# A change to a kernel

A Trainium2 kernel in Tile. Each change is traced through the code before it is run; then its result is given, and at the end why.

## The inputs

From the reference program:

~~~python
kernel_name = 'mk_gnn_ffn_d4_gnn_r16_832aa2'
~~~

The reference program's inputs, by name, type and shape:

~~~text
x: float32 [3125, 256]
src: int32 [50000]
dst: int32 [50000]
edge_type_16: int32 [50000]
edge_weight1: float32 [50000, 1]
L0_gnn_W1_l: float32 [256, 256]
L0_gnn_b1: float32 [256]
L0_gnn_W1_r: float32 [256, 256]
L0_gnn_W2_l: float32 [256, 256]
L0_gnn_b2: float32 [256]
L0_gnn_W2_r: float32 [256, 256]
L0_ffn_gamma: float32 [256]
L0_ffn_beta: float32 [256]
L0_ffn_Wr: float32 [256, 8]
L0_ffn_br: float32 [8]
L0_ffn_W1: float32 [8, 256, 512]
L0_ffn_b1: float32 [8, 512]
L0_ffn_W2: float32 [8, 512, 256]
L0_ffn_b2: float32 [8, 256]
L1_gnn_weight: float32 [8, 256, 256]
L1_gnn_w_comp: float32 [16, 8]
L1_gnn_h_bias: float32 [256]
L1_gnn_loop_weight: float32 [256, 256]
L1_ffn_gate_w: float32 [256, 8]
L1_ffn_gate_b: float32 [8]
L1_ffn_w1: float32 [8, 256, 1024]
L1_ffn_b1: float32 [8, 1024]
L1_ffn_w2: float32 [8, 1024, 256]
L1_ffn_b2: float32 [8, 256]
L2_gnn_W: float32 [256, 256]
L2_gnn_att: float32 [4, 128]
L2_ffn_Wg: float32 [256, 8]
L2_ffn_bg: float32 [8]
L2_ffn_W1: float32 [8, 256, 512]
L2_ffn_b1: float32 [8, 512]
L2_ffn_W2: float32 [8, 512, 256]
L2_ffn_b2: float32 [8, 256]
L3_gnn_W1: float32 [256, 256]
L3_gnn_al1: float32 [4, 64]
L3_gnn_ar1: float32 [4, 64]
L3_gnn_b1: float32 [256]
L3_gnn_W2: float32 [256, 256]
L3_gnn_al2: float32 [4, 64]
L3_gnn_ar2: float32 [4, 64]
L3_gnn_b2: float32 [256]
L3_ffn_sW1: float32 [256, 256]
L3_ffn_sb1: float32 [256]
L3_ffn_sW2: float32 [256, 128]
L3_ffn_sb2: float32 [128]
L3_ffn_sW3: float32 [128, 256]
L3_ffn_sb3: float32 [256]
L3_ffn_eW1: float32 [4, 256, 128]
L3_ffn_eb1: float32 [4, 128]
L3_ffn_eW2: float32 [4, 128, 64]
L3_ffn_eb2: float32 [4, 64]
L3_ffn_eW3: float32 [4, 64, 256]
L3_ffn_eb3: float32 [4, 256]
L3_ffn_gW: float32 [256, 4]
L3_ffn_gb: float32 [4]
~~~

## The kernel

This version passes the check below. Parts that the changes do not touch are left out, as marked.

~~~python
from contextlib import ExitStack, contextmanager, nullcontext
from itertools import chain
import concourse.bass as bass
import concourse.tile as tile
from concourse import mybir
from concourse.bass import IndirectOffsetOnAxis, ds
from concourse.masks import make_identity
from concourse._compat import with_exitstack
F32 = mybir.dt.float32
I32 = mybir.dt.int32
BF16 = mybir.dt.bfloat16
F16 = mybir.dt.float16
# ... lines 13 to 17 left out
P = 128
N = 3125
NT = 25
NP = NT * P
# ... lines 22 to 25 left out
GC = 4
# ... lines 27 to 29 left out
FG = -(-E // (GC * P))
CH = FG * GC
SG = 7
SC = SG * GC
NS = FG // SG
R = 16
NB = 8
HEADS = 4
HW = 65
# ... lines 39 to 49 left out
class Net:
    acc_tiles = NT
    def __init__(self, ctx, tc, ins, out, x):
        self.ctx, self.tc, self.nc, self.ins, self.out = ctx, tc, tc.nc, ins, out
        nc = self.nc
        self.keep = ctx.enter_context(tc.tile_pool(name="keep", bufs=1))
        self.scratch(ctx)
        self.banks(ctx)
        self.dram = ctx.enter_context(tc.tile_pool(name="dram", bufs=1, space=DRAM))
# ... lines 59 to 64 left out
        nc.gpsimd.iota(iota_i, pattern=[[1, P]], base=0, channel_multiplier=0)
# ... lines 66 to 68 left out
        nc.gpsimd.iota(iota_c, pattern=[[1, 1]], base=0, channel_multiplier=1)
        self.iota_col = keep.tile([P, 1], F32, name="iota_col")
        nc.vector.tensor_copy(self.iota_col, iota_c)
        self.tri = keep.tile([P, P], F32, name="tri")
        nc.vector.tensor_scalar(self.tri, self.iota_row, self.iota_col, None, op0=ALU.is_gt)
# ... lines 74 to 79 left out
        self.psum = ctx.enter_context(self.tc.tile_pool(name="psum", bufs=2, space=PSUM))
    def scratch(self, ctx):
        self.wts = ctx.enter_context(self.tc.tile_pool(name="wts", bufs=2))
        self.work = ctx.enter_context(self.tc.tile_pool(name="work", bufs=2))
# ... lines 84 to 102 left out
    def bank(self, tag="mm", bufs=4):
        return self.psum.tile([P, 512], F32, name=tag, tag=tag, bufs=bufs)
    def load_square(self, name, cols=D):
# ... lines 106 to 129 left out
        ps = self.bank("tr", 2)
# ... lines 131 to 135 left out
    def sort_edges(self):
# ... lines 137 to 143 left out
        with tc.tile_pool(name="sort", bufs=1) as sp:
# ... lines 145 to 159 left out
            nc.vector.tensor_scalar(ti, raw["dst"], 7, None, op0=ALU.logical_shift_right)
            nc.vector.tensor_copy(bk, ti)
            tl = sp.tile([EP, EF], I32, name="tl")
            nc.vector.tensor_scalar(tl, raw["dst"], P - 1, None, op0=ALU.bitwise_and)
# ... lines 164 to 172 left out
            on = sp.tile([EP, EF], F32, name="on")
# ... lines 174 to 189 left out
            gs = sp.tile([P, NT], I32, name="gs")
# ... lines 191 to 197 left out
            base = sp.tile([P, NT], F32, name="base")
# ... lines 199 to 257 left out
        oh = self.edge.tile([P, P], F32, name="oh", bufs=8)
# ... lines 259 to 266 left out
    def segment_sum(self, table, width, idx, acc, weighted=False):
# ... lines 268 to 281 left out
    def sage(self):
        nc, tc, work = self.nc, self.tc, self.work
        W = D + 1
        t1 = self.dram.tile([NP, W], F32, name="sage_t1")
        t2 = self.dram.tile([NP, W], F32, name="sage_t2")
        mv, rs = self.stats(self.x)
        with tc.tile_pool(name="sage", bufs=1) as pool, tc.tile_pool(name="edge0", bufs=2) as self.edge:
            acc = pool.tile([P, self.acc_tiles, W], F32, name="acc")
# ... lines 290 to 311 left out
                    mT = work.tile([P, 2, P], F32, name="mT", bufs=2)
# ... lines 313 to 330 left out
    def load_columns(self, name, chunks, size=P):
        nc = self.nc
        a = self.ins[name]
        rows = self.work.tile([chunks, size], F32, name="colrows", tag=f"colrows{size}", bufs=2)
        nc.sync.dma_start(out=rows, in_=bass.AP(tensor=a.tensor, offset=a.offset, ap=[[size, chunks], [1, size]]))
        ps = self.bank("tr", 2)
        nc.tensor.transpose(ps[:size, :chunks], rows, self.ident[:chunks, :chunks])
        cols = self.wts.tile([size, chunks], F32, name="cols", tag=f"cols{size}_{chunks}", bufs=2)
# ... lines 339 to 345 left out
        ps = self.bank()
# ... lines 347 to 355 left out
        nc, work = self.nc, self.work
        m = work.tile([P, NT], F32, name="m_" + tag, bufs=1)
        nc.vector.tensor_reduce(m, g, axis=AX.X, op=ALU.max)
        oh = work.tile([P, NT, ne], F32, name="oh_" + tag, tag=f"oh_{tag}{ne}", bufs=1)
# ... lines 360 to 366 left out
        nc.vector.tensor_reduce(top, oh, axis=AX.X, op=ALU.max)
# ... lines 368 to 417 left out
    def moe(self, layer):
        nc, tc = self.nc, self.tc
        pre = f"L{layer}_ffn_"
        first = layer == 0
        NE, H = 8, 512
# ... lines 423 to 487 left out
    def rgcn(self):
# ... lines 489 to 492 left out
        table = self.dram.tile([NP * R, D], F32, name="rel_table")
        wide = table.rearrange("(n r) d -> n (r d)", r=R)
        with tc.tile_pool(name="rel", bufs=1) as pool, tc.tile_pool(name="rel2", bufs=2) as pool2:
            comp = self.load_spread(pool, pre + "w_comp", R * NB)
            wf = pool.tile([P, 2, R * D], F32, name="wf")
            for b in range(NB):
                base = pool2.tile([P, 2, D], F32, name="basis", bufs=3)
# ... lines 500 to 522 left out
            acc = pool.tile([P, self.acc_tiles, D], F32, name="acc")
# ... lines 524 to 535 left out
    def switch(self):
        nc, tc, work = self.nc, self.tc, self.work
# ... lines 538 to 544 left out
        with tc.tile_pool(name="sw", bufs=1) as pool:
            zero = pool.tile([P, D], F32, name="zero")
            nc.vector.memset(zero, 0.0)
            top, low = (pool.tile([P, D], F32, name=n) for n in ("top", "low"))
# ... lines 549 to 552 left out
            with tc.tile_pool(name="swx", bufs=1) as xpool:
# ... lines 554 to 588 left out
                kept = work.tile([P, NT], F32, name="kept", bufs=1)
# ... lines 590 to 614 left out
            with tc.tile_pool(name="sw2", bufs=2) as pool2:
# ... lines 616 to 623 left out
                    rows = pool2.tile([P, CT, D], F32, name="rows")
# ... lines 625 to 660 left out
                for t in range(NT):
# ... lines 662 to 670 left out
                    ok = pool2.tile([P, D], I32, name="ok", bufs=2)
                    clean = pool2.tile([P, D], F32, name="clean", bufs=2)
                    nc.vector.memset(clean, 0.0)
                    nc.vector.tensor_tensor(ok[:r, :], yt[:r, :], yt[:r, :], op=ALU.is_equal)
# ... lines 675 to 678 left out
                    nc.vector.copy_predicated(clean[:r, :], ok[:r, :], low[:r, :])
# ... lines 680 to 694 left out
    def gat_table(self, wx, table, state, pool2):
        nc = self.nc
        W = HEADS * HW
        nc.gpsimd.memset(state, NEG)
        for t in range(NT):
            ps = self.bank()
            for k in range(2):
                nc.tensor.matmul(
                    ps[:, : W + HEADS], self.nT[:, k, t * P : (t + 1) * P], wx[:, k, :],
                    start=(k == 0), stop=(k == 1),
                )
            row = pool2.tile([P, W], F32, name="grow", bufs=3)
            nc.scalar.activation(row, ps[:, :W], AF.Copy)
            nc.vector.tensor_copy(state[:, t, :HEADS], ps[:, W : W + HEADS])
            nc.sync.dma_start(out=table[t * P : (t + 1) * P, :], in_=row)
    def gat_edges(self, table, state, acc):
        nc, H = self.nc, HEADS
        W = H * HW
# ... lines 713 to 715 left out
        for g in range(NG):
            b = self.bucket(g, uses)
            ga = self.edge.tile([P, GC, W], F32, name="ga", bufs=4)
            for j in range(GC):
                self.gather(ga[:, j, :], table, self.src_i, g * GC + j)
# ... lines 721 to 728 left out
            nc.vector.tensor_scalar(member, dT, self.iota_col, None, op0=ALU.is_equal)
            away = self.edge.tile([P, EG], F32, name="away", bufs=2)
            nc.scalar.activation(away, member, AF.Copy, scale=-NEG, bias=NEG)
            st = self.edge.tile([P, 5 * H], F32, name="st", bufs=3)
            nc.vector.tensor_copy(
                st[:, 2 * H : 4 * H].rearrange("p (o k) -> p o k", o=1), state[:, ds(b, 1), :]
# ... lines 735 to 746 left out
            nc.vector.tensor_copy(
                state[:, ds(b, 1), H:], st[:, 4 * H :].rearrange("p (o k) -> p o k", o=1)
# ... lines 749 to 776 left out
            for j in range(GC):
                oh = self.onehot(g * GC + j)
                nc.tensor.matmul(ps[:, :W], oh, ga[:, j, :], start=(j == 0), stop=(j == GC - 1))
            a = acc[:, ds(b, 1), :]
            a4 = a.rearrange("p o (h c) -> p (o h) c", h=H)
            nc.vector.tensor_mul(a4, a4, fade[:, :, None].to_broadcast([P, H, HW]))
            uses.append(nc.vector.tensor_add(a, a, ps[:, None, :W]).ins)
# ... lines 784 to 807 left out
    def gat2(self):
        nc, tc = self.nc, self.tc
        W = HEADS * HW
        table = self.dram.tile([NP, W], F32, name="gat_table2")
        self.normalize()
        with tc.tile_pool(name="gat", bufs=1) as pool, tc.tile_pool(name="gat_2", bufs=2) as pool2:
# ... lines 814 to 823 left out
            acc = pool.tile([P, NT, W], F32, name="acc")
            self.gat_table(wx, table, state, pool2)
            with tc.tile_pool(name="edge2", bufs=2) as self.edge:
                self.gat_edges(table, state, acc)
# ... lines 828 to 831 left out
    def gat3(self):
        nc, tc = self.nc, self.tc
        W = HEADS * HW
        self.normalize()
        with tc.tile_pool(name="gat", bufs=1) as pool, tc.tile_pool(name="gat_2", bufs=2) as pool2:
# ... lines 837 to 839 left out
            acc = pool.tile([P, NT, W], F32, name="acc")
            for layer in (1, 2):
                pre = "L3_gnn_"
                table = self.dram.tile([NP, W], F32, name=f"gat_table3_{layer}")
# ... lines 844 to 848 left out
                wx = self.gat_weights(pool, self.load_square(f"{pre}W{layer}"), al, ar)
                self.gat_table(wx, table, state, pool2)
                with tc.tile_pool(name="edge3", bufs=2) as self.edge:
                    self.gat_edges(table, state, acc)
# ... lines 853 to 866 left out
    def hidden(self, out, w, rhs, bias, m=P):
        nc = self.nc
        ps = self.bank()
        n = rhs[0].shape[-1]
        for k, (wk, rk) in enumerate(zip(w, rhs)):
# ... lines 872 to 874 left out
        nc, tc, work = self.nc, self.tc, self.work
# ... lines 876 to 946 left out
        )
        nc.sync.dma_start(out=self.out[full:, :], in_=self.x[:LAST, NT - 1, :])
def spread_node(edges):
    return N * (max(0, edges) / E) ** 2
def least_node(g):
    return int(max(0.0, spread_node(g * GC * P - FRONT - SLACK) - 0.01))
def most_node(g):
    return min(NP - 1, int(spread_node((g + 1) * GC * P - FRONT + SLACK) + 0.01))
def closed_before(g):
    return least_node(g) // P
def open_up_to(g):
    return most_node(g) // P + 1 if g >= 0 else 0
UP = range(FG)
DOWN = range(FG - 1, -1, -1)
CLOSES = {
# ... lines 962 to 979 stand in the diff
def window_of(g):
    for m, steep in STEEP.items():
        w = max(FULL // NB, int(steep * (g + 1) / FG + 2.0))
        if w <= MOST[m]:
            return m, w
RUNS = {m: [g for g in UP if window_of(g)[0] == m] for m in STEEP}
PART = 2
BEHIND = 4
PARTS = [
    (p * PART, gs) for p, gs in ((p, [g for g in UP if closed_before(g) // PART == p]) for p in range(NT)) if gs
]
TERMS = max(
    max(max(most_node(gs[-1]) + 1, t * P + max(window_of(g)[1] for g in gs)), (t + PART) * P) - t * P
    for t, gs in PARTS
)
# ... lines 995 to 1000 left out
class SortedNet(Net):
    acc_tiles = NT + 1
    def banks(self, ctx):
        self.psum = None
    def scratch(self, ctx):
        self.wts = self.work = None
    def bank(self, tag="mm", bufs=None):
        return self.psum.tile([P, 512], F32, name=tag, tag=tag, bufs=self.ring[tag])
# ... lines 1009 to 1024 left out
    def run(self):
        edges = {"mm": 4, "tr": 1, "wide": 1, "aux": 2}
        with self.tc.tile_pool(name="relidx", bufs=1) as self.typed:
            with self.tc.tile_pool(name="prep", bufs=1) as sp:
                with self.transposed(), self.stage(mm=3, tr=1, wide=1, aux=1, hub=2):
                    self.sage(sp)
            with self.relation_terms() as (build, made):
# ... lines 1032 to 1034 left out
                with self.tc.tile_pool(name="sw0", bufs=1) as pool:
                    kept = {0: self.switch_weights(pool, 0)}
# ... lines 1037 to 1039 left out
                    with self.tc.tile_pool(name="sw", bufs=2) as pool, self.stage():
                        self.switch_experts(pool, kept)
        with self.stage(mm=3, tr=2, wide=2, hub=1):
# ... lines 1043 to 1045 left out
        with self.stage(mm=2, tr=2, wide=1, aux=2, hub=1):
            self.gat3()
    def serve(self):
        for _ in range(2 if len(self.queue) < 2 else 4):
            if self.queue and next(self.queue[0], self) is self:
                self.queue.pop(0)
    def follow(self, active, made=()):
        for a in list(active):
            if next(a, active) is active:
                active.remove(a)
        for a in made:
            if next(a, active) is not active:
                active.append(a)
    def load_rows(self, pool, name, dtype, fill, engine):
        nc = self.nc
        rows = pool.tile([FG, GC * P], dtype, name="rows_" + name)
# ... lines 1062 to 1072 left out
    def saves(self, name, shape, dtype):
        self.saved.append((name, shape, dtype, self.dram.tile(shape, dtype, name=name + "_d")))
# ... lines 1075 to 1077 left out
    def restore(self, pool):
        for name, shape, dtype, kept in self.saved:
            tile_ = pool.tile(shape, dtype, name=name)
            self.nc.sync.dma_start(out=tile_, in_=kept)
# ... lines 1082 to 1084 left out
        ps = self.bank("wide")
# ... lines 1086 to 1092 left out
    def prepare(self, sp):
        nc, tc, keep = self.nc, self.tc, self.keep
        self.src_i = keep.tile([P, CH], I32, name="src_i")
# ... lines 1096 to 1098 left out
        self.gb = keep.tile([1, FG], I32, name="gb")
        self.gl = keep.tile([1, NS], I32, name="gl")
        self.low = keep.tile([P, FG], F32, name="low")
        self.high = keep.tile([P, FG], F32, name="high")
        self.opens = keep.tile([P, NS], F32, name="opens")
        rows = SC * HEADS
# ... lines 1105 to 1116 left out
        src, dst = list(
            zip(self.load_rows(sp, "src", I32, 0, nc.gpsimd), self.load_rows(sp, "dst", I32, -1, nc.gpsimd))
# ... lines 1119 to 1125 left out
        nc.vector.tensor_copy(dstf, dst)
        slot = sp.tile(shape, I32, name="slot")
        nc.vector.tensor_scalar(slot, dst, P - 1, None, op0=ALU.bitwise_and)
# ... lines 1129 to 1132 left out
        self.dstc = self.typed.tile([P, CH], F32, name="dstc")
        self.to_chunks(self.dstc, dstf)
        first = sp.tile([P, 4 * FG], F32, name="first", tag="square")
        nc.vector.memset(first, 0.0)
        low = sp.tile([FG, 4], F32, name="lowbits")
        lowi = sp.tile([FG, 6], I32, name="lowi")
        for k, e in enumerate((0, GC * P - 1)):
            edge, bits, tile_ = (lowi[:, 3 * k + i : 3 * k + i + 1] for i in range(3))
            nc.vector.tensor_scalar(edge, dst[:, e : e + 1], 0, None, op0=ALU.max)
            nc.vector.tensor_scalar(bits, edge, P - 1, None, op0=ALU.bitwise_and)
            nc.vector.tensor_scalar(tile_, edge, 7, None, op0=ALU.logical_shift_right)
            nc.vector.tensor_copy(low[:, 2 * k : 2 * k + 2], lowi[:, 3 * k + 1 : 3 * k + 3])
        for k in range(4):
            nc.vector.tensor_scalar(
                first[:FG, k * FG : (k + 1) * FG], self.ident[:FG, :FG], low[:, k : k + 1], None,
                op0=ALU.mult,
            )
        ps = self.bank("wide")
        nc.tensor.matmul(ps[:, : 4 * FG], self.ones, first, start=True, stop=True)
# ... lines 1152 to 1155 left out
        slots = ps[:, :FG]
        nc.vector.tensor_scalar(self.low, slots, self.iota_col, None, op0=ALU.is_le)
        nc.vector.tensor_scalar(self.high, slots, self.iota_col, None, op0=ALU.is_gt)
        ends = ps[:, 2 * FG : 3 * FG].rearrange("p (s k) -> p s k", k=SG)
        nc.vector.tensor_scalar(self.opens, ends[:, :, SG - 1], self.iota_col, None, op0=ALU.is_equal)
# ... lines 1161 to 1164 left out
    def gat_masks(self, sp):
# ... lines 1166 to 1168 left out
        rows = SC * HEADS
        shape = [FG, GC * P]
        loads = [
            self.load_rows(sp, name, dtype, 0, nc.vector) for name, dtype in (("edge_weight1", F32), ("edge_type_16", I32))
        ]
        for load in loads:
            next(load)
# ... lines 1176 to 1181 left out
        for _ in range(4):
            yield
        wgt, typ = (next(load) for load in loads)
# ... lines 1185 to 1191 left out
        at = sp.tile([P, NT, FG - GH], BF16, name="at")
        for t in range(NT):
            nc.vector.tensor_scalar(at[:, t, :], reach[:, GH:], float(t), None, op0=ALU.is_equal)
# ... lines 1195 to 1197 left out
        ci = sp.tile([rows, SC], I32, name="ci")
        nc.gpsimd.iota(ci, pattern=[[-HEADS, SC]], base=0, channel_multiplier=1)
# ... lines 1200 to 1211 left out
        nc.vector.tensor_scalar(
            self.head_of, self.iota_row[:rows, :HEADS], hd[:, 0:1], None, op0=ALU.is_equal
# ... lines 1214 to 1218 left out
        ends = []
        for k, e in enumerate((0, P - 1)):
            pick = sp.tile([P, HEADS], F32, name="pick", bufs=2)
            nc.vector.tensor_scalar(
                pick, self.iota_col.to_broadcast([P, HEADS]), float(e), None, op0=ALU.is_equal
            )
            ps = self.bank("wide")
            nc.tensor.matmul(ps[:HEADS, :CH], pick, self.dstc, start=True, stop=True)
            end = sp.tile([HEADS, CH], F32, name=f"end{k}")
            nc.vector.tensor_copy(end, ps[:HEADS, :CH])
            ends.append(end)
        yield
        within = sp.tile([HEADS, CH], F32, name="within")
        nc.vector.tensor_tensor(within, ends[0], ends[1], op=ALU.not_equal)
        apart = sp.tile([HEADS, CH + 1], F32, name="apart")
        nc.vector.memset(apart, 1.0)
        nc.vector.tensor_tensor(
            apart[:, 1:CH], ends[0][:, 1:], ends[1][:, : CH - 1], op=ALU.not_equal
# ... lines 1237 to 1247 left out
        H = NS // 2
# ... lines 1249 to 1275 left out
    def bucket(self, g, uses, tiles=None):
        tiles = self.gb if tiles is None else tiles
        with self.tc.issue_after(uses[-2]) if len(uses) > 1 else nullcontext():
            return self.nc.vector.value_load(tiles[0:1, g : g + 1], min_val=0, max_val=NT - 1)
    def onehots(self, g):
        oh = self.edge.tile([P, GC, P], F32, name="oh", bufs=3)
        return self.onehots_of(g, oh)
    def kept_onehots(self, g):
        oh = self.edge.tile([P, GC, P], F32, name="oh", bufs=3)
        self.nc.sync.dma_start(out=oh, in_=self.oh_d[g])
        return oh
    def onehots_of(self, g, oh):
        self.nc.vector.tensor_tensor(
            oh, self.iota_row[:, None, :].to_broadcast([P, GC, P]),
            self.dl[:, g * GC : (g + 1) * GC, None].to_broadcast([P, GC, P]), op=ALU.is_equal,
        )
        return oh
    def add_group(self, acc, b, g, ps, width):
        nc = self.nc
        for mask, t in ((self.low, b), (self.high, b + 1)):
            a = acc[:, ds(t, 1), :].rearrange("p o d -> p (o d)")
            last = nc.vector.scalar_tensor_tensor(
                a, ps[:, :width], mask[:, g : g + 1], a, op0=ALU.mult, op1=ALU.add
            )
        return last.ins
    def segment_sum(self, table, width, idx, acc, close, weighted=False, aside=None, order=DOWN, skip=0, kept=None):
        nc = self.nc
        uses, active, self.queue = [], [], []
        last = behind(skip) if skip else ()
        for g in order:
            if g < skip:
                continue
            b = self.bucket(g, uses)
            chunks = range(max(g * GC, FRONT // P), (g + 1) * GC)
            ga = self.edge.tile([P, GC, width], F32, name="ga", bufs=5)
            ps = self.bank()
            if not weighted:
                ohs = self.onehots(g)
                if kept is not None:
                    nc.sync.dma_start(out=kept[g], in_=ohs)
            for c in chunks:
                j = c - g * GC
                self.gather(ga[:, j, :], table, idx, c)
                oh = self.onehot(c, True) if weighted else ohs[:, j, :]
                nc.tensor.matmul(
                    ps[:, :width], oh, ga[:, j, :], start=(c == chunks[0]), stop=(c == chunks[-1])
                )
            self.added = self.add_group(acc, b, g, ps, width)
# ... lines 1324 to 1331 stand in the diff
                pass
        self.follow(active, [close(t) for t in last])
        while active or self.queue:
            self.follow(active)
            self.serve()
    def sage(self, sp):
        nc, tc, work = self.nc, self.tc, self.work
        W = D + 1
        Q = 5
        t1 = self.dram.tile([NP, W], F32, name="sage_t1")
        t2 = self.dram.tile([NP, W], F32, name="sage_t2")
        with tc.tile_pool(name="sage", bufs=1) as pool, tc.tile_pool(name="edge0", bufs=2) as self.edge:
            acc = pool.tile([P, NT + 1, W], F32, name="acc")
            masks = self.prepare(sp)
            next(masks)
            for q in range(0, NT, Q):
                rows = work.tile([P, Q, W], F32, name="rows_q", bufs=2)
                nc.vector.memset(rows[:, :, D], 1.0)
                self.normal_tiles(work, rows[:, :, :D], self.x, range(q, q + Q))
                self.stored = nc.sync.dma_start(
                    out=t1[q * P : (q + Q) * P, :].rearrange("(t p) d -> p t d", p=P), in_=rows
                ).ins
                for i in range(Q):
                    self.turn(rows[:, i, :], q + i)
# ... lines 1356 to 1366 stand in the diff
                clear = self.clear_slots(masking)
                for _ in self.keep_members(masking):
                    next(clear, None)
                    yield
# ... lines 1371 to 1377 stand in the diff
                    wl = self.load_square(f"L0_gnn_W{layer + 1}_l")
                    wr = self.load_square(f"L0_gnn_W{layer + 1}_r")
                    b = self.load_row(f"L0_gnn_b{layer + 1}")
                def close(t):
                    deg = work.tile([P, 1], F32, name="deg", bufs=3)
                    nc.vector.tensor_scalar(deg, acc[:, t, D:], 1.0, None, op0=ALU.max)
                    nc.vector.reciprocal(deg, deg)
                    mean = work.tile([P, D], F32, name="mean", bufs=3)
                    nc.vector.tensor_scalar(mean, acc[:, t, :D], deg, None, op0=ALU.mult)
                    yield
                    pt = self.bank("aux")
                    for k in range(2):
                        nc.tensor.transpose(
                            pt[:, k * P : (k + 1) * P], mean[:, k * P : (k + 1) * P], self.ident
                        )
                    mT = work.tile([P, 2, P], F32, name="mT", bufs=3)
                    nc.scalar.activation(mT, pt[:, : 2 * P].rearrange("p (k n) -> p k n", k=2), AF.Copy)
                    yield
                    ps = self.bank("aux")
                    for k in range(2):
                        nc.tensor.matmul(ps[:, :D], mT[:, k, :], wl[:, k, :], start=(k == 0), stop=False)
                    for k in range(2):
                        nc.tensor.matmul(
                            ps[:, :D], self.nT[:, k, t * P : (t + 1) * P], wr[:, k, :], start=False, stop=False
                        )
                    nc.tensor.matmul(ps[:, :D], self.ones[0:1, :], b, start=False, stop=True)
                    if layer == 1:
                        n = rows_of(t)
                        nc.vector.tensor_add(self.x[:n, t, :], self.x[:n, t, :], ps[:n, :D])
                        return
                    row = work.tile([P, W], F32, name="row", bufs=4)
                    nc.scalar.activation(row[:, :D], ps[:, :D], AF.Relu)
                    nc.scalar.activation(row[:, D:], self.ones[:, 0:1], AF.Copy)
                    nc.sync.dma_start(out=t2[t * P : (t + 1) * P, :], in_=row)
                    yield
                    ps = self.bank("aux")
                    for k in range(2):
                        nc.tensor.transpose(ps[:, k * P : (k + 1) * P], row[:, k * P : (k + 1) * P], self.ident)
                    nc.scalar.activation(
                        self.nT[:, :, t * P : (t + 1) * P], ps[:, : 2 * P].rearrange("p (k n) -> p k n", k=2), AF.Copy
                    )
                self.segment_sum(
                    (t1, t2)[layer], W, self.src_i, acc, close, aside=aside[layer], skip=HG,
                    kept=None if layer else self.oh_d,
                )
            late.close()
    def count_hub(self, pool, hub):
        nc, n = self.nc, HG * GC
        cols = NT * SUB
        iota = []
        for name, width, base in (("lo", P, 0), ("key", cols, 1)):
            i = pool.tile([P, width], I32, name=f"iota_{name}_i")
            nc.gpsimd.iota(i, pattern=[[1, width]], base=base, channel_multiplier=0)
# ... lines 1431 to 1490 stand in the diff
        nc = self.nc
        loaded = {}
        def load(g):
            if g < FG:
                loaded[g] = pool.tile([P, GC * P], BF16, name="slots", bufs=3)
                nc.sync.dma_start(out=loaded[g], in_=self.dl_d[g : g + 1, :].to_broadcast([P, GC * P]))
        load(GH)
        load(GH + 1)
        for g in range(GH, FG):
            yield
            load(g + 2)
            member = pool.tile([P, GC * P], BF16, name="member", bufs=2)
            nc.vector.tensor_scalar(member, loaded.pop(g), self.iota_col, None, op0=ALU.is_equal)
            nc.sync.dma_start(out=self.member_d[g], in_=member)
            if g < HG:
# ... lines 1506 to 1508 left out
    def clear_slots(self, pool):
# ... lines 1510 to 1516 left out
        for r in range(0, NE8 * REG, half * P):
            zero = zeros[r // (GC * P) % 2]
            if r % (GC * P) == 0:
                with self.tc.issue_after(self.added):
# ... lines 1521 to 1526 left out
    def turn(self, src, t):
        nc = self.nc
        ps = self.bank("tr")
        for k in range(2):
            nc.tensor.transpose(ps[:, k * P : (k + 1) * P], src[:, k * P : (k + 1) * P], self.ident)
        nc.scalar.activation(
            self.nT[:, :, t * P : (t + 1) * P], ps[:, : 2 * P].rearrange("p (k n) -> p k n", k=2), AF.Copy
        )
    def normal_tiles(self, pool, out, src, ts):
# ... lines 1536 to 1539 left out
        for i, t in enumerate(ts):
# ... lines 1541 to 1544 left out
        for i, t in enumerate(ts):
# ... lines 1546 to 1548 left out
    def argmax(self, pool, g, rank, n, ne, tag):
# ... lines 1550 to 1552 left out
        oh = pool.tile([P, n, ne], F32, name="oh" + tag, bufs=2)
        nc.vector.tensor_tensor(oh, g, m[:, :, None].to_broadcast([P, n, ne]), op=ALU.is_equal)
# ... lines 1555 to 1557 left out
        nc.vector.tensor_reduce(top, oh, axis=AX.X, op=ALU.max)
        nc.vector.tensor_tensor(oh, ranks, top[:, :, None].to_broadcast([P, n, ne]), op=ALU.is_equal)
        return m, oh
    def moe(self, layer, build=None):
        nc, tc = self.nc, self.tc
        pre = f"L{layer}_ffn_"
        first = layer == 0
        NE, H = NE8, 512
        HC = H // P
        Q = 5
        W = 2 * H
        with tc.tile_pool(name="moe", bufs=1) as pool, tc.tile_pool(name="moe2", bufs=2) as pool2:
            wg = pool.tile([P, 2, NE], F32, name="wg")
            nc.sync.dma_start(
                out=wg, in_=self.ins[pre + ("Wr" if first else "Wg")].rearrange("(k p) e -> p k e", p=P)
            )
            bg = self.load_row(pre + ("br" if first else "bg"), NE)
            if first:
# ... lines 1576 to 1588 left out
            nc.vector.tensor_scalar(real, self.iota_col, float(LAST), None, op0=ALU.is_lt)
            slot_i = self.keep.tile([P, NT, 2], I32, name="slot_i", bufs=1)
            chosen = pool.tile([P, NT, 2, NE], F32, name="chosen")
            slot = pool.tile([P, NT, 2], F32, name="slot")
            from_i = self.keep.tile([P, NT, 2], I32, name="from_i", bufs=1)
            share = self.keep.tile([P, NT, 2], F32, name="share", bufs=1)
            for q in range(0, NT, Q):
                ts = range(q, q + Q)
                rows = pool2.tile([P, Q, D], F32, name="rows_n", bufs=2)
                if first:
# ... lines 1599 to 1624 left out
                if first:
# ... lines 1626 to 1648 left out
                for k, oh in enumerate((oh1, oh2)):
# ... lines 1650 to 1653 left out
                for i, t in enumerate(ts):
# ... lines 1655 to 1664 left out
            plan, shift = self.group_plan(pool, count, NE, W, HC)
# ... lines 1666 to 1672 left out
            raws, lifted, halves, ends = {}, {}, {}, {}
            def pick(engine, k, g, most):
                done = ends.setdefault(engine, [])
                with tc.issue_after(done[-2]) if len(done) > 1 else nullcontext():
                    return engine.value_load(plan[0:1, k, g : g + 1], min_val=0, max_val=most)
            def load(g):
                off = pick(nc.sync, 0, g, NE * REG - GS)
                raws[g] = pool2.tile([P, D], F32, name="raw", bufs=4)
                ends[nc.sync].append(nc.sync.dma_start(out=raws[g], in_=self.slots_d[ds(off, GS), :]).ins)
            def lift(g):
# ... lines 1683 to 1689 left out
                ea = pick(nc.scalar, 1, g, (NE - 1) * W)
                ends.setdefault(nc.scalar, []).append(
                    nc.scalar.activation(w.rearrange("p k h -> p (k h)"), was[:, ds(ea, W)], AF.Copy).ins
                )
                lifted[g] = bT, w
            def rise(g):
                eb = pick(nc.vector, 2, g, (NE - 1) * HC)
# ... lines 1697 to 1705 left out
                bias = b1[:, ds(eb, HC), None].to_broadcast([P, HC, GS])
                ends[nc.vector].append(
# ... lines 1708 to 1711 left out
            def fall(g):
                hT = halves.pop(g)
                ew = pick(nc.tensor, 1, g, (NE - 1) * W)
                ed = pick(nc.vector, 3, g, (NE - 1) * D)
                ps = self.bank()
                for f in range(HC):
                    last = nc.tensor.matmul(
                        ps[:, :D], hT[:, f, :], wbs[:, ds(ew + f * D, D)], start=(f == 0), stop=(f == HC - 1)
                    )
                ends[nc.tensor].append(last.ins)
                y = pool2.tile([P, D], F32, name="y", bufs=3)
                ends[nc.vector].append(nc.vector.tensor_add(y, ps[:, :D], b2[:, ds(ed, D)]).ins)
# ... lines 1724 to 1729 left out
            for g in range(MG):
# ... lines 1731 to 1737 left out
                for _ in range(3):
                    if build is not None:
                        next(build, None)
            if build is not None:
                for _ in build:
                    pass
        self.routed = from_i, share
    def group_plan(self, pool, count, NE, W, HC):
# ... lines 1746 to 1749 left out
        ti = pool.tile([P, NE], I32, name="total_i")
        nc.vector.tensor_copy(ti, total)
        nc.vector.tensor_scalar(ti, ti, GS.bit_length() - 1, None, op0=ALU.logical_shift_right)
# ... lines 1753 to 1771 left out
        plan = pool.tile([1, 4, MG], I32, name="plan")
        nc.vector.tensor_sub(begin, gid, begin)
        nc.vector.tensor_scalar(begin, begin, float(GS), None, op0=ALU.mult)
        nc.vector.scalar_tensor_tensor(begin, e, float(REG), begin, op0=ALU.mult, op1=ALU.add)
        nc.vector.tensor_scalar(plan[:, 0, :], begin, float(NE * REG - GS), None, op0=ALU.min)
        for k, size in enumerate((W, HC, D)):
# ... lines 1778 to 1796 left out
    def relation_terms(self):
        with self.tc.tile_pool(name="rel", bufs=1) as pool:
# ... lines 1799 to 1801 left out
            self.base = pool.tile([1, CH], I32, name="base_i")
            with ExitStack() as making:
                pool2 = making.enter_context(self.tc.tile_pool(name="rel_w", bufs=1))
                yield self.weigh_relations(pool2), making.close
    def weigh_relations(self, pool):
# ... lines 1807 to 1813 left out
        pick = pool.tile([P, P], F32, name="pick_last")
        nc.vector.tensor_scalar(pick, self.iota_col.to_broadcast([P, P]), float(P - 1), None, op0=ALU.is_equal)
        ps = self.bank("wide")
        nc.tensor.matmul(ps[:, :CH], pick, self.dstc, start=True, stop=True)
        last = pool.tile([P, CH], F32, name="last")
        nc.vector.tensor_copy(last, ps[:, :CH])
        yield
        base = pool.tile([P, CH], F32, name="base")
        for t, gs in PARTS:
            for g in gs:
                m, w = window_of(g)
                ends, out = (a[:, g * GC : (g + 1) * GC].rearrange("p (s m) -> p s m", m=m) for a in (last, base))
# ... lines 1826 to 1834 left out
        of = pool.tile([P, CH], F32, name="of_type", tag="last")
# ... lines 1836 to 1878 left out
    def relation_edges(self):
        nc, tc = self.nc, self.tc
        with tc.tile_pool(name="relacc", bufs=1) as pool, tc.tile_pool(name="edge1", bufs=2) as self.edge:
# ... lines 1882 to 1888 left out
            def close(a, first, ts):
                own = {}
                for t in ts:
                    own[t] = self.edge.tile([P, D], F32, name="own", bufs=4)
                    nc.sync.dma_start(out=own[t], in_=self.own_d[t * P : (t + 1) * P, :])
                for t in ts:
                    ps, o = self.bank("wide"), (t - first) * P
                    for k in range(2):
                        for b in range(NB):
                            nc.tensor.matmul(
                                ps[:, :D], a[:, k * NB + b, o : o + P], self.basis[:, k, b, :],
                                start=(k == 0 and b == 0), stop=(k == 1 and b == NB - 1),
                            )
                        yield
                    nc.vector.tensor_add(own[t], own[t], ps[:, :D])
                    r = rows_of(t)
                    xt = self.x[:r, t, :]
                    nc.vector.scalar_tensor_tensor(xt, own[t][:r, :], 0.0, xt, op0=ALU.max, op1=ALU.add)
                    self.queue.append(route(t))
            uses, active, self.queue, spread = [], [], [], {}
            self.posted, self.routes, due = [], 0, []
            sums = terms(0)
            self.spread_terms(0, spread)
            for i, (t, gs) in enumerate(PARTS):
# ... lines 1913 to 1930 left out
                sums = coming
# ... lines 1932 to 1970 left out
    def switch_route(self, pool):
# ... lines 1972 to 1985 left out
        nc.vector.tensor_scalar(tok, tok, self.iota_col, None, op0=ALU.add)
        base = pool.tile([P, NE], F32, name="base")
# ... lines 1988 to 1990 left out
        def route(t):
# ... lines 1992 to 2037 left out
            pos, eid, kept, to = (spot[:, i : i + 1] for i in range(4))
# ... lines 2039 to 2052 left out
    def post(self, before=None):
# ... lines 2054 to 2081 left out
                raws[e] = pool2.tile([P, CT, D], F32, name="rows")
# ... lines 2083 to 2138 left out
            held = pool.tile([P, D], F32, name="held", bufs=2)
# ... lines 2140 to 2166 left out
    def table_row(self, wx, table, er, pool, t, src, tags=("tr", "mm")):
        nc = self.nc
        ps = self.bank(tags[0])
# ... lines 2170 to 2174 left out
        ps = self.bank(tags[1])
# ... lines 2176 to 2189 left out
        tiles = {}
# ... lines 2191 to 2199 left out
        ps = self.bank("tr")
# ... lines 2201 to 2208 left out
        ps = self.bank("tr")
# ... lines 2210 to 2235 left out
    def gat_weigh(self, s, tiles, carry, erw, er, out):
# ... lines 2237 to 2267 left out
        ends = edge.tile([n, 2], F32, name="ends", bufs=2)
# ... lines 2269 to 2302 left out
        ps = self.bank("tr")
# ... lines 2304 to 2350 left out
    def gat_terms(self, s, er):
        nc, edge = self.nc, self.edge
        g0, g1 = max(s * SG, GH), (s + 1) * SG
        t0, t1 = closed_before(g0), open_up_to(g1 - 1)
# ... lines 2355 to 2366 left out
        parts = edge.tile([P, SG, HEADS, 3], BF16, name="parts", bufs=2)
# ... lines 2368 to 2375 left out
    def gat_edges(self, table, er, acc, pool, close):
        nc = self.nc
        nc.vector.memset(acc, 0.0)
        first = pool.tile([HEADS, 1], F32, name="no_carry", bufs=1)
        nc.vector.memset(first, NEG)
        self.marked, self.queue = [], []
        carry, uses, weighed, reached, active, tiles = [first], [], [], [], [], {}
        hub = self.edge.tile([P, D + HEADS], F32, name="hub_out", bufs=1)
        aside = self.gat_hub(table, er, hub)
# ... lines 2385 to 2398 left out
        for _ in chain(adding, aside):
            pass
        nc.scalar.activation(acc[:, 0, :], hub, AF.Copy)
        self.follow(active, [close(t) for t in behind(GH)])
# ... lines 2403 to 2405 left out
    def gat_hub(self, table, er, out):
# ... lines 2407 to 2409 left out
        def counts(c):
# ... lines 2411 to 2439 left out
        ps = self.bank("hub")
# ... lines 2441 to 2449 left out
        low = edge.tile([P, HEADS], F32, name="hub_low", bufs=1)
# ... lines 2451 to 2453 left out
        low = by_node(low, "hub_below")
# ... lines 2455 to 2457 left out
        sums = self.bank("hub")
        zs = edge.tile([P, 3, HEADS * P], F32, name="hub_z", bufs=1)
        kept = {}
# ... lines 2461 to 2517 left out
    def elu_low(self, h, r):
        low = self.work.tile([P, D], F32, name="low_part", bufs=2)
# ... lines 2520 to 2525 left out
        nc.vector.scalar_tensor_tensor(h, h, 0.0, low, op0=ALU.max, op1=ALU.add)
# ... lines 2527 to 2534 left out
    def gat2(self):
        nc, tc = self.nc, self.tc
        table = self.dram.tile([NP, D + HEADS], F32, name="gat_table2")
        with tc.tile_pool(name="gat", bufs=1) as pool:
            self.restore(pool)
            acc = pool.tile([P, NT + 1, D + HEADS], F32, name="acc")
# ... lines 2541 to 2553 left out
            with tc.tile_pool(name="edge2", bufs=2) as self.edge:
                def close(t):
                    r = rows_of(t)
                    h = self.gat_tile(acc, t, r)
                    low = self.elu_low(h, r)
                    yield
                    self.elu_add(h, low, t, r)
                self.gat_edges(table, er, acc, pool, close)
    def gat3(self):
# ... lines 2563 to 2566 left out
        with tc.tile_pool(name="gat", bufs=1) as pool:
            self.restore(pool)
            acc = pool.tile([P, NT + 1, D + HEADS], F32, name="acc")
# ... lines 2570 to 2583 left out
            with tc.tile_pool(name="edge3", bufs=2) as self.edge:
                nc.vector.memset(ers[1], 0.0)
                def close_first(t):
# ... lines 2587 to 2589 left out
                    low = self.elu_low(h, r)
# ... lines 2591 to 2600 left out
                def close(t):
                    r = rows_of(t)
                    hid = self.work.tile([P, D], F32, name="hid_row", bufs=2)
                    nc.sync.dma_start(out=hid, in_=hid_d[t * P : (t + 1) * P, :])
                    nc.vector.tensor_add(hid[:r, :], hid[:r, :], bias[1][:r, :])
                    yield
                    h = self.gat_tile(acc, t, r)
                    nc.vector.tensor_add(h, h, hid[:r, :])
                    low = self.elu_low(h, r)
                    yield
                    self.elu_add(h, low, t, r)
                    if t in LASTS:
                        self.queue.append(self.expert_block(experts, LASTS[t]))
                self.gat_edges(tables[1], ers[1], acc, pool, close)
    def expert_weights(self, pool):
        nc, ins = self.nc, self.ins
# ... lines 2617 to 2619 left out
        def load(name, shape, source, rows=None, **sizes):
# ... lines 2621 to 2645 left out
        w["pick"] = pool.tile([NE, NE, E2], F32, name="se_pick")
        nc.vector.tensor_copy(w["pick"], self.ident[:NE, :NE, None].to_broadcast([NE, NE, E2]))
# ... lines 2648 to 2678 left out
        rows = pool.tile([P, 2, most], F32, name="se_h1", bufs=1).rearrange("p k (n o) -> p (k n o)", o=1)
        rows = rows[:, : n * D].rearrange("p (n d) -> p n d", d=D)
# ... lines 2681 to 2776 left out
def edges_unsorted(tc, ins):
    nc = tc.nc
    F = GC * P
    with tc.tile_pool(name="fit", bufs=1) as pool, tc.tile_pool(name="fit_ps", bufs=1, space=PSUM) as psum:
        dst = ins["dst"]
# ... lines 2782 to 2787 left out
        nc.gpsimd.iota(before_i, pattern=[[1, FG]], base=-1, channel_multiplier=-1)
        before = pool.tile([FG, FG], F32, name="before")
        nc.vector.tensor_copy(before, before_i)
        nc.vector.tensor_scalar(before, before, 0.0, None, op0=ALU.is_equal)
# ... lines 2792 to 2796 left out
        ps = psum.tile([P, 512], F32, name="last")
# ... lines 2798 to 2817 left out
        for m, steep in STEEP.items():
            n = GC // m
            parts = val.rearrange("g (s f) -> g s f", s=n)
# ... lines 2821 to 2826 left out
            gs = RUNS[m]
# ... lines 2828 to 2831 left out
        sums = pool.tile([FG, 2], F32, name="sums")
# ... lines 2833 to 2838 left out
        ps = psum.tile([P, 512], F32, name="count")
# ... lines 2840 to 2862 left out
    arrays, ins = {}, {}
# ... lines 2864 to 2866 left out
        ins[name] = nc.dram_tensor(f"in_{name}", a.shape, mybir.dt.from_np(a.dtype), kind="ExternalInput").ap()
# ... lines 2868 to 2872 left out
~~~

## The check

Each version is built for the chip and then run in the instruction-level simulator with its race detector on. The run must end, and the outputs must be finite and agree with the reference within bounds. A version can fail by a data race, a semaphore race, a deadlock, NaN or inf, wrong values, a read of memory that it has not written, or a refusal by the build. The simulator fills memory that was never written with NaN and refuses most reads of bytes that still belong to an earlier tile. Tile gives a tile its slot at its first write; tiles of one tag take their slots in the order in which the code first writes them, while other ready work may be reordered; a deadlock over slots is found when the kernel is built.

## Change 1, to the kernel above

~~~diff
--- before.py
+++ after.py
@@ -962,18 +962,10 @@
     UP: [range(closed_before(g), closed_before(g + 1) if g + 1 < FG else NT) for g in UP],
     DOWN: [range(open_up_to(g) - 1, open_up_to(g - 1) - 1, -1) for g in UP],
 }
-HUB = 2
-SUB = 16
+HUB = 4
+SUB = 18
 HG = next(g for g in UP if open_up_to(g) > HUB)
 GH = next(g for g in UP if open_up_to(g) > 1)
-HUBS = [
-    [
-        g for g in range(HG)
-        if least_node(g) // SUB <= q
-        and most_node(g) // SUB >= q
-    ]
-    for q in range(HUB * P // SUB)
-]
 FULL = 128
 STEEP = {4: 78.2, 2: 42.05, 1: 23.1}
 MOST = {4: 16, 2: 18, 1: P}
@@ -1324,8 +1316,7 @@
             uses.append(self.added)
             self.follow(active, [close(t) for t in CLOSES[order][g]] if g > skip or not skip else ())
             self.serve()
-            if aside is not None:
-                next(aside, None)
+            for _ in range(2 if kept is not None else 3):
                 next(aside, None)
         if skip:
             for _ in aside:
@@ -1356,11 +1347,10 @@
             next(masks)
             counts, late = ExitStack(), ExitStack()
             counting = counts.enter_context(tc.tile_pool(name="counting", bufs=1))
-            hub = counting.tile([P, NT, HUB * P], F32, name="hub")
+            hub = counting.tile([P, NT, HUB * P], F16, name="hub")
             def second():
-                yield from self.hub_sum(t2, W, hub, acc)
                 self.hub_d = self.dram.tile([P, NT, P], F32, name="hub_d")
-                nc.sync.dma_start(out=self.hub_d, in_=hub[:, :, :P])
+                yield from self.hub_sums(counting, t2, W, hub, acc, self.hub_d)
                 counts.close()
                 masking = late.enter_context(tc.tile_pool(name="masking", bufs=1))
                 yield from self.gat_masks(masking)
@@ -1371,7 +1361,7 @@
                 yield from clear
             self.oh_d = self.dram.tile([FG, P, GC, P], F32, name="oh_d")
             self.member_d = self.dram.tile([FG, P, GC * P], BF16, name="member_d")
-            aside = chain(self.count_hub(counting, hub), self.hub_sum(t1, W, hub, acc)), second()
+            aside = chain(self.count_hub(counting, hub), self.hub_sums(counting, t1, W, hub, acc)), second()
             for layer in range(2):
                 (nc.vector if layer else nc.gpsimd).memset(acc, 0.0)
                 with tc.issue_after(self.stored):
@@ -1431,60 +1421,77 @@
             f = pool.tile([P, width], F16, name=f"iota_{name}")
             nc.vector.tensor_copy(f, i)
             iota.append(f)
-        dst = pool.tile([P, n], I32, name="hub_dst")
-        nc.vector.tensor_copy(dst, self.dstc[:, :n])
+        nc.vector.memset(hub, 0.0)
+        pick = pool.tile([P, P], F32, name="pick_end")
+        nc.vector.tensor_scalar(pick, self.iota_col.to_broadcast([P, P]), float(P - 1), None, op0=ALU.is_equal)
+        ps = self.bank("hub")
+        nc.tensor.matmul(ps[:, :n], pick, self.dstc[:, :n], start=True, stop=True)
+        base = pool.tile([P, n], F32, name="hub_base")
+        for m, gs in RUNS.items():
+            c, c2 = gs[0] * GC, min(gs[-1] + 1, HG) * GC
+            if c < c2:
+                ends, out = (a[:, c:c2].rearrange("p (s m) -> p s m", m=m) for a in (ps, base))
+                nc.vector.tensor_scalar(
+                    out, ends[:, :, m - 1 :].to_broadcast([P, (c2 - c) // m, m]), float(1 - SUB), 0.0,
+                    op0=ALU.add, op1=ALU.max,
+                )
+        offset = pool.tile([1, n], I32, name="hub_offset")
+        nc.vector.tensor_copy(offset, base[0:1, :])
         parts = []
         for name, of, op, by in (
             ("hi", self.src_i[:, :n], ALU.logical_shift_right, 7),
             ("lo", self.src_i[:, :n], ALU.bitwise_and, P - 1),
-            ("sub", dst, ALU.logical_shift_right, SUB.bit_length() - 1),
-            ("low", dst, ALU.bitwise_and, SUB - 1),
         ):
             i = pool.tile([P, n], I32, name=f"hub_{name}_i", tag="hub_i")
             nc.vector.tensor_scalar(i, of, by, None, op0=op)
             f = pool.tile([P, n], F32, name=f"hub_{name}")
             nc.vector.tensor_copy(f, i)
             parts.append(f)
-        hi, lo, sub, low = parts
-        nc.vector.tensor_scalar(hi, hi, float(SUB), 1.0, op0=ALU.mult, op1=ALU.add)
-        nc.vector.tensor_add(low, low, hi)
-        yield
-        for q, gs in enumerate(HUBS):
-            if not gs:
-                nc.gpsimd.memset(hub[:, :, q * SUB : (q + 1) * SUB], 0.0)
-                continue
-            c, m = gs[0] * GC, len(gs) * GC
-            key = pool.tile([P, n], F32, name="hub_key", bufs=2)
-            nc.vector.scalar_tensor_tensor(
-                key[:, :m], sub[:, c : c + m], float(q), low[:, c : c + m], op0=ALU.is_equal, op1=ALU.mult
-            )
-            ps = self.bank("hub")
-            for g in gs:
-                for k in range(g * GC, (g + 1) * GC):
+        key, lo = parts
+        nc.vector.tensor_scalar(key, key, float(SUB), 1.0, op0=ALU.mult, op1=ALU.add)
+        nc.vector.tensor_add(key, key, self.dstc[:, :n])
+        nc.vector.tensor_sub(key, key, base)
+        yield
+        added = []
+        for g in range(HG):
+            m = window_of(g)[0]
+            for c in range(g * GC, (g + 1) * GC, m):
+                ps = self.bank("hub")
+                for k in range(c, c + m):
                     a = pool.tile([P, P], F16, name="hub_a", bufs=4)
                     b = pool.tile([P, cols], F16, name="hub_b", bufs=4)
                     nc.vector.tensor_scalar(a, iota[0], lo[:, k : k + 1], None, op0=ALU.is_equal)
-                    nc.vector.tensor_scalar(b, iota[1], key[:, k - c : k - c + 1], None, op0=ALU.is_equal)
+                    nc.vector.tensor_scalar(b, iota[1], key[:, k : k + 1], None, op0=ALU.is_equal)
                     nc.tensor.matmul(ps[:, :cols], a, b, start=(k == c), stop=(k == c + m - 1))
-                yield
-            nc.scalar.activation(
-                hub[:, :, q * SUB : (q + 1) * SUB], ps[:, :cols].rearrange("p (h w) -> p h w", w=SUB), AF.Copy
-            )
-    def hub_sum(self, table, width, hub, acc):
+                with self.tc.issue_after(added[-2]) if len(added) > 1 else nullcontext():
+                    o = nc.vector.value_load(offset[0:1, c : c + 1], min_val=0, max_val=HUB * P - SUB)
+                part = hub[:, :, ds(o, SUB)]
+                added.append(
+                    nc.vector.tensor_add(part, part, ps[:, :cols].rearrange("p (h w) -> p h w", w=SUB)).ins
+                )
+            yield
+    def hub_sums(self, pool, table, width, hub, acc, kept=None):
+        for t in range(0, HUB, 2):
+            yield from self.hub_sum(pool, table, width, hub, acc, t, None if t else kept)
+    def hub_sum(self, pool, table, width, hub, acc, first, kept):
         nc, Q = self.nc, 5
-        sums = [self.bank("hub") for _ in range(HUB)]
+        sums = {first + i: self.bank("hub") for i in range(2)}
         for q in range(0, NT, Q):
             rows = self.work.tile([P, Q, width], F32, name="rows_q", bufs=2)
             nc.sync.dma_start(out=rows, in_=table[q * P : (q + Q) * P, :].rearrange("(t p) d -> p t d", p=P))
             for i in range(Q):
-                for t, ps in enumerate(sums):
+                counts = pool.tile([P, 2 * P], F32, name="counts", bufs=3)
+                nc.scalar.activation(counts, hub[:, q + i, first * P : (first + 2) * P], AF.Copy)
+                if kept is not None:
+                    nc.sync.dma_start(out=kept[:, q + i, :], in_=counts[:, :P])
+                for t, ps in sums.items():
                     nc.tensor.matmul(
-                        ps[:, :width], hub[:, q + i, t * P : (t + 1) * P], rows[:, i, :],
+                        ps[:, :width], counts[:, (t - first) * P : (t - first + 1) * P], rows[:, i, :],
                         start=(q + i == 0), stop=(q + i == NT - 1),
                     )
                 if i % 2:
                     yield
-        for t, ps in enumerate(sums):
+        for t, ps in sums.items():
             nc.vector.tensor_add(acc[:, t, :], acc[:, t, :], ps[:, :width])
         yield
     def keep_members(self, pool):
~~~

### Trace

1. Hunks in order.
- Constants: HUB 2→4, SUB 16→18, HUBS removed. HG grows; `cols = NT * SUB` becomes 450.
- `segment_sum`: `next(aside, None)` runs 2 or 3 times per group; the `aside is not None` guard goes.
- `sage`: `hub` becomes F16 [128, 25, 512]; `second` calls `hub_sums` with `self.hub_d` as `kept`; the first `aside` uses `hub_sums`.
- `count_hub`: memset of `hub`; matmul `pick` × `dstc` into a "hub" bank; `hub_base`, `hub_offset`; new key; one "hub" bank per window; VectorE add into `hub[:, :, ds(o, SUB)]`.
- `hub_sums`/`hub_sum`: two passes of two node tiles; new tag "counts" F32 [128, 256], bufs=3; DMA to `kept`.

2. The removed guard. If `aside` is None, `next(None, None)` raises a TypeError at build. The printed call in `SortedNet.sage` passes `aside=aside[layer]`. `relation_edges` has its own loop (`uses, active, self.queue, spread = ...`), and `gat_edges` uses `gat_hub`. `run` calls `sage`, the switch and gat stages. No other printed caller reaches this `segment_sum`. Some lines of `relation_edges` are left out.

3. SBUF. `hub` before: 25 × 256 × 4 = 25,600 bytes; after: 25 × 512 × 2 = 25,600 bytes. "counts" adds 3 × 1024 = 3,072. `pick_end` adds 512. `hub_b` goes from 4 × 800 to 4 × 900, and the key iotas grow 300 bytes. The [P, n] tiles grow with HG. `open_up_to(g) > 4` needs `most_node` ≥ 512, so the edge fraction is about sqrt(512/3125) = 0.405, against sqrt(128·2/3125) = 0.286 before. `ps[:, : 4 * FG]` fits one bank, so FG ≤ 128 and n ≤ about 210 columns, under 1 KiB per tile. The total cannot be formed; growth is a few KiB.

4. PSUM shapes and slots. 450 fp32 = 1,800 bytes, inside one 2 KiB bank. The stage has `hub=2`. In `count_hub` the first `ps` is read only by the `base` instructions, after which the window banks rotate: matmuls, then the add that releases them. In `hub_sum`, `sums` takes two banks, first written at q + i = 0, released by the final adds; pass t = 2 takes them after those adds. `gat_masks` uses "wide". Tiles are written and released in code order, so no slot cycle forms. Each group starts with `start=(k == c)` or `q + i == 0`, one group per bank.

5. Windows. Is every destination of a window within SUB of its base? `base = max(end − 17, 0)` with end the destination at partition 127 of the window's last chunk, sorted largest. `window_of` picks m only if `w <= MOST[m]`: 16 for m = 4, 18 for m = 2, 128 for m = 1. For m = 4: 78.2·x + 2 < 17 holds for x = (g+1)/FG < 0.19. For m = 2: 42.05·x + 2 < 19 holds for x < 0.4043. With SLACK ignored, g = HG satisfies ((g+1)·512 − FRONT + SLACK)/E ≥ 0.4048, so the last hub group g = HG − 1 has ((g+1)·512 − FRONT + SLACK)/E < 0.4048. Since FG·512 ≥ E and front padding is counted in FG, x for that group is near 0.40 less SLACK/E plus a FRONT term. If it did fall to m = 1, w = int(23.1·0.405 + 2) = 11, raised to 16 by `FULL // NB`; still ≤ 18. So every hub window has w ≤ 18. That w bounds the true spread is what `edges_unsorted` checks over STEEP and RUNS; its deciding lines are left out, and `weigh_relations` uses the same windows and ends. A true spread estimate: d(node)/dchunk = 2N·x/CH; with CH near 400, at x = 0.4 this is 6.25 per chunk, 12.5 over two chunks, under 18.

6. The `base` loop. RUNS[m] is contiguous because steep·(g+1) rises with g; runs start on group bounds, multiples of GC = 4, so `(s m)` divides. `c < c2` skips runs past HG. An empty run would break `gs[0]`, but the thresholds 0.19 and 0.40 leave all three filled. The runs cover columns 0 to n, so `base` is fully written before `tensor_copy(offset, base[0:1, :])`. The input is one PSUM tensor with a stride-0 inner dim; legal for VectorE.

7. Keys. `key = hi·18 + 1 + dst − base`, hi ≤ 24, dst − base in 0..17, so key is 1..450, matching `iota` base 1 and width 450; F16 is exact up to 2048. Column key − 1 = h·18 + w, matching `(h w)` with w = 18. Front padding: dst −1, src 0, base 0, key = 0, which matches no column. A window whose end is −1 gets base max(−18, 0) = 0. Padding sits in windows near node 0, where base is 0 as long as end ≤ 17, which the spread bound gives.

8. The offset. The largest destination in hub groups is `most_node(HG − 1)` ≤ 511, so base ≤ 494 = `HUB * P - SUB`; `ds(494, 18)` ends at 512. In bounds.

9. The add into F16. `nc.vector.tensor_add(part, part, ps...)` writes F16 in SBUF at a register offset. The Trainium skill, "PSUM — Partial Sum Buffer", restricts narrow writes for PSUM only; element alignment holds for any o. One PSUM input. The sum is an elementwise add with an F16 output, not a reduction or accumulator output; whether the builder's low-precision check covers it the Trainium skill does not say. Values are integer edge counts per (source, destination) pair, exact to 2048. `nc.vector.memset(hub, 0.0)` precedes the first read, on the same tile.

10. `hub_sum`. `counts` copies F16 to F32 on ScalarE, so the matmul keeps F32 on both operands. Pass 0 reads columns 0..255, pass 2 reads 256..511. lhsT is [source row, 128 destinations], as before. `kept[:, q + i, :]` for q + i = 0..24 writes all of `hub_d` with destination tile 0, the same data as the old DMA of `hub[:, :, :P]`, only in pass 0 (`None if t else kept`). The bufs=3 rotation waits on the DMA and matmul reads through tile tracking.

11. Trace order against the table and `acc`. Layer 0: `t1` is fully stored before the loop. `acc` memset is traced at the start of each layer, before any `aside` step; the adds to `acc[:, 0..3]` come after and before `close(t) for t in last`, since `for _ in aside` drains it. Layer 1: `t2` is written by layer-0 closes, all finished before `segment_sum` returns. Tile 3 also gets the `low` add of group HG; both are additive on VectorE. `behind(skip)` is left out; it takes skip = HG as its argument. `self.added` in `clear_slots` is set on the first group.

12. Registers. `value_load` per window is held by `issue_after(added[-2])`, which limits live registers as `bucket` does.

13. Weighing. No certain fault turned up. The riskiest new access is the register-offset F16 add into `hub`, closed by the memset, by `max_val=HUB * P - SUB` and by w ≤ 18. Remaining possibilities are a builder refusal (low precision or SBUF space) and a window wider than 18. The version is expected to pass.

Verdict before the run: it passes the check (chance of passing: 70 in 100).

### Result

The version deadlocked.

~~~text
DeadlockException: Deadlock detected!
Tile counts_4754 (needed by I-4755, InstActivation from kernel.py::1484) is waiting for a slot of tag 'counts' (without tag= or offset=, a tile's tag is its name) of pool 'counting' (bufs=3); all of that tag's slots are held by counts_4739, counts_4744, counts_4749.
Tile oh_4935 (needed by I-4936, InstTensorTensor from kernel.py::1280) is waiting for a slot of tag 'oh' (without tag= or offset=, a tile's tag is its name) of pool 'edge0' (bufs=3); all of that tag's slots are held by oh_4714, oh_4787, oh_4855.
Tile aux_4621 (needed by I-4622, InstMatmult from kernel.py::1380) is waiting for a slot of tag 'aux' (without tag= or offset=, a tile's tag is its name) of pool 'psum' (bufs=1); all of that tag's slots are held by aux_4616.
Tile mT_4619 (needed by I-4620, InstActivation from kernel.py::1384) is waiting for a slot of tag 'mT' (without tag= or offset=, a tile's tag is its name) of pool 'work' (bufs=3); all of that tag's slots are held by mT_4604, mT_4609, mT_4614.
If the tiles on a line above must be live at the same time, raise bufs= for their tag or give some of them another tag.
  line 2876, in kernel: with tile.TileContext(nc) as tc:
~~~

## Trying a fix

The `mT` line shows three held tiles and `mT_4619` waiting. `aux_4621`, wanted by a transpose, belongs to a fifth `close`. `HUB = 4` set this off: `behind(skip)`, left out, likely now gives five tiles instead of three, and one `follow` starts them all. Each `mT` is freed by its close's third-step matmuls, whose "aux" tile is traced after `aux_4621`. That waits for `aux_4616`, which is freed only by the copy into `mT_4619`: a cycle. `counts_4754` and `oh_4935` are layer 1 work, likely waiting behind `t2`. With `mT` widened, five `row` tiles at bufs=4 would close the same cycle through "aux". A repair must bound the closes in one step; starting one per `follow` mends both tags without more memory. `gat_edges` passes the unchanged `GH`.

~~~diff
--- before.py
+++ after.py
@@ -1322,5 +1322,6 @@
             for _ in aside:
                 pass
-        self.follow(active, [close(t) for t in last])
+        for t in last:
+            self.follow(active, [close(t)])
         while active or self.queue:
             self.follow(active)
~~~

Each `follow` advances older closes before it starts one more, so an `mT` or `row` is consumed before the next close writes its own, and the single "aux" bank always has a path to release. SBUF, PSUM and arithmetic stay as they were. What remains are faults that the deadlock hid: a window wider than `SUB = 18`, or a wrong value through the register-offset F16 add. The windows were argued safe, so a pass is likely. Chance of passing: 82 in 100.

The patched version passed the check.

The run confirms that starting the tail's closes one per `follow` ends the deadlock, and no second fault showed; the patched version was not run on a chip. That five `row` tiles would also deadlock stays untested. Five closes was marked likely, since `behind` is left out. The patch cures the fault and keeps the whole change. It gives up starting the tail's closes together. The try's "must bound the closes in one step" is too strict: with five closes, five slots each for `mT` and `row` would also break both cycles, at the price of SBUF; that was not run. `gat_edges` has the same idiom, safe here with `GH` unchanged.

## Why change 1 failed

The rule comes from the message and from Tile's slot order: a tag has `bufs` slots, and its tiles are first written in code order, so when the release of every tile held in a full tag depends, directly or through other tags, on a later tile of that same tag that is still waiting for a slot, no release comes. Before the change the same lines were protected by a `last` that likely fitted the three `mT` slots. The build yields no program; these waits are unsatisfiable.

On a chip. The build stops while the instructions are being ordered, so no program exists and nothing reaches a chip.

The trace in hindsight. Step 11 stopped at "`behind(skip)` is left out; it takes skip = HG as its argument." It assumed that a larger HG leaves the tail of `segment_sum` safe. The body of `behind` was not needed: the printed `CLOSES[DOWN]`, `g > skip` and `open_up_to(g) > HUB` leave at least five tiles for `last`. No step counted the tiles of `close` against its tags.

Step 4's "no slot cycle forms" was argued only for the "hub" banks and the `sums` pair. It was stated without that limit, and is false for the kernel. So is its ground, that tiles are "released in code order": it is the first writes within a tag that keep that order, and here the releases never come.

The byte counts of step 3 and the thresholds of step 5 recount correctly; "CH near 400" was a guess. The risks of step 13 (F16 add, SBUF space, window width) all stand in the patched version and did not fail the check. Its list of remaining possibilities was incomplete: a deadlock over slots was not on it.

To carry over. When a constant changes how many generators are started together and advanced in lockstep, count the tiles each holds across a `yield` against `bufs` of every tag in the generator body, unchanged code included, and above all where a one-slot PSUM tag is shared between stages. A count above `bufs` is only the sign to look further: five `mean` tiles at `bufs=3` do not block, because the transposes that free the first ones need no later `mean` tile.
